# A change to a kernel

A Trainium2 kernel in Tile. Each change is traced through the code before it is run; then its result is given, and at the end why.

## The inputs

The reference program's inputs, by name, type and shape:

~~~text
L0_attn_hidden_states: float32 [8, 256, 256]
L0_attn_Wq: float32 [2048, 256]
L0_attn_Wk: float32 [2048, 256]
L0_attn_Wv: float32 [4096, 256]
L0_attn_Wo: float32 [256, 4096]
L0_attn_Wq_conv: float32 [2048, 128, 4]
L0_attn_bq_conv: float32 [2048]
L0_attn_Wk_conv: float32 [2048, 128, 4]
L0_attn_bk_conv: float32 [2048]
L0_attn_Wg: float32 [16, 256]
L0_attn_bg: float32 [16]
L0_attn_Wb: float32 [16, 256]
L0_attn_bb: float32 [16]
L0_ffn_gate_w: float32 [256, 7]
L0_ffn_expert_bias: float32 [7]
L0_ffn_shared_w1: float32 [1, 256, 256]
L0_ffn_shared_w2: float32 [1, 128, 256]
L0_ffn_routed_w1: float32 [7, 256, 256]
L0_ffn_routed_w2: float32 [7, 128, 256]
L1_attn_w_qkv: float32 [768, 256]
L1_attn_w_swiglu: float32 [2048, 256]
L1_attn_w_out: float32 [256, 1024]
L1_ffn_gate_w: float32 [8, 256]
L1_ffn_w1: float32 [8, 176, 256]
L1_ffn_w2: float32 [8, 176, 256]
L1_ffn_w3: float32 [8, 256, 176]
L1_ffn_sw1: float32 [352, 256]
L1_ffn_sw2: float32 [352, 256]
L1_ffn_sw3: float32 [256, 352]
L2_attn_wq: float32 [256, 256]
L2_attn_bq: float32 [256]
L2_attn_wk: float32 [256, 256]
L2_attn_bk: float32 [256]
L2_attn_wv: float32 [256, 256]
L2_attn_bv: float32 [256]
L2_attn_wo: float32 [256, 256]
L2_attn_bo: float32 [256]
L2_ffn_Wsh_up: float32 [2, 256, 128]
L2_ffn_Wsh_down: float32 [2, 128, 256]
L2_ffn_Wrt_up: float32 [16, 256, 128]
L2_ffn_Wrt_down: float32 [16, 128, 256]
L2_ffn_W_router: float32 [256, 16]
L3_attn_Wq: float32 [16, 256]
L3_attn_Wk: float32 [16, 256]
L3_attn_Wog: float32 [256, 256]
L3_attn_Wig: float32 [256, 256]
L3_attn_g_weight: float32 [256]
L3_ffn_W_router: float32 [8, 256]
L3_ffn_W_sgate: float32 [1, 256]
L3_ffn_Ws_gate_up: float32 [256, 1408]
L3_ffn_Ws_down: float32 [704, 256]
L3_ffn_We_gate_up: float32 [8, 256, 352]
L3_ffn_We_down: float32 [8, 176, 256]
~~~

## The kernel

This version passes the check below. Parts that the changes do not touch are left out, as marked.

~~~python
from contextlib import ExitStack
import numpy as np
import concourse.bass as bass
import concourse.tile as tile
from concourse import mybir
from concourse._compat import with_exitstack
F32 = mybir.dt.float32
I32 = mybir.dt.int32
AF = mybir.ActivationFunctionType
ALU = mybir.AluOpType
AX = mybir.AxisListType
PSUM = bass.MemoryType.PSUM
DRAM = bass.MemoryType.DRAM
P = 128
B, S, D = 8, 256, 256
T = B * S
NT = T // P
NB = T // 512
# ... lines 19 to 24 stand in the diff
    i = np.arange(P)
    eye = np.eye(P, dtype=np.float32)
    c["ident"] = eye
    c["triu"] = (i[:, None] <= i[None, :]).astype(np.float32)
    c["ones"] = np.ones((P, P), np.float32)
    c["maskneg"] = np.where(i[None, :] <= i[:, None], 0.0, NEG).astype(np.float32)
    c["blk"] = ((i[:, None] <= i[None, :]) & (i[:, None] // 32 == i[None, :] // 32)).astype(np.float32)
    z = np.zeros((P, P), np.float32)
    c["dinit"] = np.concatenate([eye, z, eye, eye, z, eye], 1)
    first = (np.arange(2 * S) % 32 == 0).astype(np.float32)
    c["first"] = np.broadcast_to(first, (P, 2 * S))
    c["later"] = np.broadcast_to(1.0 - first, (P, 2 * S))
    same = (i[:, None] // NT == i[None, :] // NT).astype(np.float32)
    c["same"] = same
# ... lines 39 to 49 stand in the diff
        n += v.shape[1]
    return np.concatenate([np.asarray(v, np.float32) for v in c.values()], 1), at
_CONST, _AT = _constants()
def _kmaj(w):
    return np.ascontiguousarray(w.reshape(KD2, P, -1).transpose(1, 0, 2))
def _up(mats, rows):
    out = np.zeros((P, rows // P, len(mats), KD2, P), np.float32)
    for m, w in enumerate(mats):
        full = np.zeros((D, rows), np.float32)
        full[:, : w.shape[1]] = w
        out[:, :, m] = full.reshape(KD2, P, rows // P, P).transpose(1, 2, 0, 3)
    return out
def _down(w, rows):
    full = np.zeros((rows, D), np.float32)
# ... lines 64 to 72 left out
def _layout(i):
# ... lines 74 to 76 left out
    up = cat([g["L0_ffn_routed_w1"], g["L0_ffn_shared_w1"]], 0)
# ... lines 78 to 122 left out
    a["a3_og"] = _kmaj(g["L3_attn_Wog"].T)
    a["a3_ig"] = _kmaj(g["L3_attn_Wig"].T)
    a["a3_g"] = g["L3_attn_g_weight"].reshape(1, D)
    return {k: np.ascontiguousarray(v) for k, v in a.items()}
class Net:
    def __init__(self, ctx, tc, io):
        self.tc, self.nc, self.io = tc, tc.nc, io
        nc = self.nc
        self.const = ctx.enter_context(tc.tile_pool(name="const", bufs=1))
        self.flow = ctx.enter_context(tc.tile_pool(name="flow", bufs=1))
# ... lines 133 to 145 stand in the diff
            nc.sync.dma_start(t, io["x"][i * P : (i + 1) * P, :])
            self.x.append(t)
# ... lines 148 to 153 stand in the diff
        self.nc.sync.dma_start(t, self.io["const"][:, lo:hi])
        return t
    def load(self, pool, name, parts=1):
        src = self.io[name]
        t = pool.tile(list(src.shape), F32, tag=name, name=name, bufs=1)
        n = src.shape[1]
        step = -(-n // parts)
        for lo in range(0, n, step):
            hi = min(n, lo + step)
            self.nc.sync.dma_start(t[:, lo:hi], src[:, lo:hi])
        return t
    def row(self, pool, name):
# ... lines 166 to 169 left out
    def bank(self, tag, bufs=2):
        return self.psum.tile([P, 512], F32, tag=tag, name=tag, bufs=bufs)
    def rstd(self, out, var, scale, eps):
        nc = self.nc
        nc.vector.tensor_scalar(out, var, scale, eps, ALU.mult, ALU.add)
        nc.scalar.activation(out, out, AF.Sqrt)
        nc.vector.reciprocal(out, out)
    def to_columns(self, tiles, j):
        nc = self.nc
        hT = self.flow.tile([P, KD2, 512], F32, tag=f"hT{j}", name=f"hT{j}")
        for k in range(KD2):
            ps = self.bank("t")
            for q in range(4):
# ... lines 183 to 211 stand in the diff
        n = wr.shape[2]
        ps = self.bank("t")
        for i in range(NT):
            for k in range(KD2):
                nc.tensor.matmul(
                    ps[:, i * n : (i + 1) * n],
                    lhsT=hT[i // 4][:, k, (i % 4) * P : (i % 4 + 1) * P],
                    rhs=wr[:, k, :],
                    start=(k == 0),
                    stop=(k == KD2 - 1),
                )
        lg = pool.tile([P, NT, n], F32, tag="lg", name="lg")
        nc.vector.tensor_copy(lg, ps[:, : NT * n].rearrange("p (i e) -> p i e", e=n))
        return lg
    def softmax(self, pool, lg, e):
        nc = self.nc
        m = pool.tile([P, NT], F32, tag="r_m", name="r_m")
        nc.vector.tensor_reduce(m, lg, AX.X, ALU.max)
        p = pool.tile([P, NT, e], F32, tag="r_p", name="r_p")
        nc.vector.tensor_tensor(p, lg, m.unsqueeze(2).to_broadcast([P, NT, e]), ALU.subtract)
        nc.scalar.activation(p, p, AF.Exp)
        s = pool.tile([P, NT], F32, tag="r_s", name="r_s")
        nc.vector.tensor_reduce(s, p, AX.X, ALU.add)
        nc.vector.reciprocal(s, s)
        nc.vector.tensor_tensor(p, p, s.unsqueeze(2).to_broadcast([P, NT, e]), ALU.mult)
        return p
    def top2(self, pool, p, e, out):
        nc = self.nc
        prio = self.c[f"prio{e}"].rearrange("p (i e) -> p i e", e=e)
        full = [P, NT, e]
        sel = []
        cur = p
        for n in range(2):
            m = pool.tile([P, NT], F32, tag="r_m", name="r_m")
            nc.vector.tensor_reduce(m, cur, AX.X, ALU.max)
            eq = pool.tile(full, F32, tag=f"r_eq{n}", name=f"r_eq{n}")
# ... lines 248 to 252 left out
            if n == 0:
                cur = pool.tile(full, F32, tag="r_cur", name="r_cur")
# ... lines 255 to 257 left out
    def rows_of(self, pool, w, n):
        nc = self.nc
        out = []
        for lo in range(0, n * NT, P):
            r = min(P, n * NT - lo)
            ps = self.bank("t")
            nc.tensor.transpose(ps[:r, :P], w[:, lo : lo + r], self.c["ident"])
            t = pool.tile([P, P], F32, tag="r_rows", name="r_rows")
            nc.vector.tensor_copy(t[:r, :], ps[:r, :P])
            out.append((lo, r, t))
        return out
    def by_token(self, rows, n):
        d = self.dram.tile([n * NT, P], F32, tag="wt", name="wt")
# ... lines 271 to 451 stand in the diff
    def glu_block(self, pool, hT, j, up, dn, func, weights, scale, gate=None):
        nc = self.nc
        nch, nm = up.shape[1], up.shape[2]
        mids = []
        for c in range(nch):
            ps = []
            for m in range(nm):
                t = self.bank("up", 4)
                for k in range(KD2):
                    nc.tensor.matmul(t, lhsT=up[:, c, m, k, :], rhs=hT[:, k, :], start=(k == 0), stop=(k == KD2 - 1))
                ps.append(t)
            mid = pool.tile([P, 512], F32, tag="mid", name="mid", bufs=nch + 4)
# ... lines 464 to 485 left out
def _moe_rows(d, e, width, shared=None):
    def of(c):
        out, lo = [], 0
        while lo < P:
# ... lines 490 to 496 left out
            lo = hi
        return out
    return of
def ffn0(net, w, fill=None):
    nc, tc = net.nc, net.tc
    with tc.tile_pool(name="f0", bufs=2, reuse_waits="tile") as pool:
        hT = net.normed()
        E, R = 7, 7 * NT
        lg = net.logits(pool, hT, w["f0_r"])
# ... lines 506 to 513 left out
        junk = pool.tile([R, P], F32, tag="junk", name="junk", bufs=1)
# ... lines 515 to 519 left out
        for bit in range(29, -1, -1):
            nc.vector.tensor_scalar(cand.bitcast(I32), thr.bitcast(I32), 1 << bit, None, ALU.bitwise_or)
            cnt = pool.tile([R, 1], F32, tag="cnt", name="cnt")
            nc.vector.tensor_scalar(junk, sc, cand[:, 0:1], None, ALU.is_ge, ALU.add, accum_out=cnt)
            hit = pool.tile([R, 1], F32, tag="hit", name="hit")
            nc.vector.scalar_tensor_tensor(hit, total(cnt, "same"), CAP - 0.5, cand, ALU.is_ge, ALU.mult)
# ... lines 526 to 530 left out
        above = pool.tile([R, P], F32, tag="above", name="above", bufs=1)
# ... lines 532 to 537 left out
        nc.vector.tensor_scalar(room, total(n_above, "same"), -1.0, float(CAP), ALU.mult, ALU.add)
        before = pool.tile([R, 1], F32, tag="before_n", name="before_n", bufs=1)
        nc.vector.tensor_copy(before, total(n_equal, "before"))
# ... lines 541 to 545 left out
        wt = pool.tile([R, P], F32, tag="wt_sb", name="wt_sb", bufs=1)
# ... lines 547 to 549 left out
class ValueOut:
    HK = 16
    def __init__(self, net, keep, pool):
        self.net, self.pool = net, pool
        self.vo = keep.tile([P, self.HK, KD2, D], F32, tag="vo", name="vo", bufs=1)
        self.at = 0
        self.ws = {}
    def fetch(self, h):
        for n in "vo":
            t = self.pool.tile([P, 2, D], F32, tag=f"w{n}", name=f"w{n}", bufs=3)
            self.net.nc.sync.dma_start(t, self.net.io[f"a0_{n}"][h])
            self.ws[n, h] = t
    def step(self):
        if self.at == KD2 * self.HK:
            return
        nc = self.net.nc
        h, k = divmod(self.at, KD2)
        self.at += 1
        if h == 0 and k == 0:
            self.fetch(0)
            self.fetch(1)
        if k == 0 and h + 2 < self.HK:
            self.fetch(h + 2)
        ps = self.net.bank("up", 4)
        for vb in range(2):
            nc.tensor.matmul(
                ps[:, :D],
                lhsT=self.ws["v", h][:, vb, k * P : (k + 1) * P],
                rhs=self.ws["o", h][:, vb, :],
                start=(vb == 0),
                stop=(vb == 1),
            )
        nc.scalar.copy(self.vo[:, h, k, :], ps[:, :D])
# ... lines 583 to 585 left out
def attn0(net, vo):
    nc, tc = net.nc, net.tc
    HK = 16
    with tc.tile_pool(name="a0", bufs=2, reuse_waits="tile") as pool:
        hT = net.normed()
# ... lines 591 to 594 left out
        gb = pool.tile([32, T], F32, tag="gb", name="gb", bufs=1)
        for j in range(NB):
            ps = net.bank("t")
            for k in range(KD2):
                nc.tensor.matmul(ps[:32, :], lhsT=wgb[:, k, :], rhs=hT[j][:, k, :], start=(k == 0), stop=(k == KD2 - 1))
            nc.scalar.activation(gb[:, j * 512 : (j + 1) * 512], ps[:32, :], AF.Sigmoid, bias=bgb[:, 0:1])
        dec = pool.tile([HK, B, 384], F32, tag="dec", name="dec", bufs=1)
        beta = gb[:HK, :].rearrange("p (b t) -> p b t", b=B)
        nc.vector.tensor_copy(dec[:, :, 0:256], beta)
        nc.vector.tensor_copy(dec[:, :, 256:384], beta[:, :, 128:256])
        nc.vector.memset(dec[:, :, 0:1], 0.0)
# ... lines 606 to 611 stand in the diff
        gate = pool.tile([P, NT, 32], F32, tag="gate", name="gate", bufs=1)
        nc.vector.tensor_copy(gate, ps.rearrange("p (i n) -> p i n", n=32))
        pads = []
        for n in range(4):
            t = pool.tile([P, 2, 259], F32, tag=f"pad{n}", name=f"pad{n}", bufs=1)
            nc.gpsimd.memset(t, 0.0)
            pads.append(t)
# ... lines 619 to 644 left out
        before = None
        for h in range(HK):
# ... lines 647 to 652 left out
            for j in range(NB):
# ... lines 654 to 686 left out
                for n in "qk":
# ... lines 688 to 693 left out
                            start=(tap == 0),
                            stop=(tap == 3),
                        )
                    t = pool.tile([P, 512], F32, tag=f"{n}T", name=f"{n}T")
                    nc.scalar.activation(t, pc, AF.Silu, bias=bias[n][:, h : h + 1])
# ... lines 699 to 722 stand in the diff
    nc, tc = net.nc, net.tc
    EPS = 1.1920929e-07
    with tc.tile_pool(name="a1", bufs=2, reuse_waits="tile") as pool:
        wqkv = net.load(pool, "a1_qkv", parts=2)
        up = net.load(pool, "a1_up", parts=4)
        dn = net.load(pool, "a1_dn", parts=2)
        triu = net.constant(pool, "triu")
        ones = net.constant(pool, "ones")
        with tc.tile_pool(name="a1k", bufs=1, reuse_waits="tile") as keep:
            rows = net.normed(keep)
            qkv, rr = [], []
            for j in range(NB):
                ss = pool.tile([P, 4], F32, tag="ss", name="ss")
                scaled = []
                for q in range(4):
                    h, x = rows[j][q], net.x[4 * j + q]
                    nc.gpsimd.tensor_tensor(x, x, h, ALU.add)
                    junk = pool.tile([P, D], F32, tag="junk", name="junk")
# ... lines 741 to 746 left out
                hT = net.to_columns(scaled, j)
                r = keep.tile([P, 8], F32, tag=f"r{j}", name=f"r{j}")
                for q in range(4):
# ... lines 750 to 761 left out
                    for n in range(2):
                        junk = pool.tile([P, D], F32, tag="junk", name="junk")
# ... lines 764 to 771 left out
            for j in range(NB):
                outs = []
                last = None
                for q in range(4):
# ... lines 776 to 779 left out
                    eq = pool.tile([P, D], F32, tag="eq", name="eq")
# ... lines 781 to 784 left out
                    if i % 2:
                        nc.tensor.matmul(cum, lhsT=ones, rhs=last, start=True, stop=False)
                    nc.tensor.matmul(cum, lhsT=triu, rhs=wf, start=(i % 2 == 0), stop=True)
                    last = wf
                    nc.vector.tensor_scalar(eq, eq, 1.0, None, ALU.add)
                    nc.vector.scalar_tensor_tensor(eq, cum[:, D:], 1e-6, eq, ALU.add, ALU.mult)
                    nc.vector.reciprocal(eq, eq)
                    y = pool.tile([P, D], F32, tag="yv", name="yv", bufs=5)
                    nc.vector.tensor_tensor(y, cum[:, :D], eq, ALU.mult)
                    outs.append(y)
                yT.append(net.to_columns(outs, j))
# ... lines 796 to 802 stand in the diff
    V = HD + 1
    def __init__(self, net, pool, keep):
        self.net, self.nc, self.pool = net, net.nc, pool
        nc = self.nc
        self.maskneg = net.constant(keep, "maskneg")
        lo, hi = _AT["ones"]
        one = net.io["const"][0:8, lo:hi].unsqueeze(1).to_broadcast([8, 2 * self.NC, P])
        self.sets = []
        for n in range(2):
            t = {}
            for k, shape in (
                ("qs", [P, self.NC, S]),
                ("ks", [P, self.NC, S]),
                ("qm", [P, self.NC, 2, S]),
                ("km", [P, self.NC, 2, S]),
            ):
                t[k] = keep.tile(shape, F32, tag=f"{k}{n}", name=f"{k}{n}")
                nc.gpsimd.memset(t[k], 0.0)
            nc.sync.dma_start(t["ks"].rearrange("r c (h t) -> r (c h) t", h=2)[8:P:16], one)
            self.sets.append(t)
        self.qd = net.dram.tile([256, T], F32, tag="qd", name="qd", bufs=1)
        self.kd = net.dram.tile([256, T], F32, tag="kd", name="kd", bufs=1)
        self.v = []
        for i in range(NT):
            t = keep.tile([P, 32 * self.V + 32], F32, tag=f"v{i}", name=f"v{i}")
            nc.gpsimd.memset(t, 1.0)
            self.v.append(t)
        self.p0, self.p1, self.mx, self.o = {}, {}, {}, {}
    def load(self, b):
        t = self.sets[b % 2]
        for src, whole, masked in ((self.qd, "qs", "qm"), (self.kd, "ks", "km")):
            by = src.rearrange("(c p g r) t -> p g r c t", c=self.NC, p=2, g=4)
            for p in range(2):
                for g in range(4):
                    lo = 32 * g + 16 * p
# ... lines 838 to 840 left out
    def first(self, unit, r):
# ... lines 842 to 847 left out
        ps = self.net.bank("a", 3)
        half, i = divmod(r, 6)
        g = 2 * half + i % 2
        rows = slice(32 * g, 32 * g + 32)
# ... lines 852 to 872 left out
        nc.vector.tensor_reduce(out, by, AX.X, ALU.min, negate=True)
    def turn(self, unit):
        nc = self.nc
        b, ch = divmod(unit, 2)
        t = self.sets[b % 2]
        mx = self.mx.pop(unit).rearrange("q u c p g -> q u (c p g)")
        ps = self.net.bank("t")
        for u in range(2):
            nc.tensor.transpose(ps[:16, u * P : (u + 1) * P], mx[:, u, :], self.net.c["ident"])
        nm = self.pool.tile([16, S], F32, tag="nm", name="nm", bufs=3)
        nc.scalar.copy(nm, ps[:16, :S])
        for cc in range(2):
            for p in range(2):
                n = 8 * cc + 4 * p
                nc.sync.dma_start(t["qm"][16 * p + 8 : P : 32, 2 * ch + cc, p, :], nm[n : n + 4, :])
# ... lines 888 to 891 left out
        ps = self.net.bank("b", 3)
        half, i = divmod(r, 6)
        g = 2 * half + i % 2
        rows = slice(32 * g, 32 * g + 32)
# ... lines 896 to 924 left out
    def values(self, unit, cc):
        nc = self.nc
        b, ch = divmod(unit, 2)
        c = 2 * ch + cc
        po = self.net.bank("t").rearrange("r (p q) -> r p q", p=2)
        for p in range(2):
            for half in range(2):
                for g in range(4):
                    h = 8 * c + 4 * p + g
                    lhsT = self.v[2 * b + half][:, h * self.V : h * self.V + 32]
                    rows = slice(32 * g, 32 * g + 32)
                    if half == 0:
                        nc.tensor.matmul(po[rows, p, :], lhsT=lhsT, rhs=self.p0[unit, cc, g][:, p, :], start=True, stop=False)
                    else:
                        nc.tensor.matmul(
                            po[rows, p, P:S], lhsT=lhsT, rhs=self.p1[unit, g][:, 2 * cc + p, :], start=False, stop=True
                        )
        oc = self.pool.tile([P, 2, S], F32, tag="oc", name="oc")
        nc.scalar.copy(oc, po)
        return oc
# ... lines 945 to 948 left out
        ps = self.net.bank("t")
# ... lines 950 to 952 left out
                nc.tensor.transpose(ps[:, n * P : (n + 1) * P], oc[:, p, u * P : (u + 1) * P], self.net.c["ident"])
# ... lines 954 to 956 left out
        rs = self.pool.tile([P, 16], F32, tag="rs2", name="rs2")
# ... lines 958 to 966 left out
        nc, net = self.nc, self.net
# ... lines 968 to 973 left out
                nc.tensor.transpose(tp[:, n * P : (n + 1) * P], of[:, k * P : (k + 1) * P], net.c["ident"])
# ... lines 975 to 978 left out
        nc, net = self.nc, self.net
# ... lines 980 to 986 left out
def attn2(net):
    nc, tc = net.nc, net.tc
    with (
        tc.tile_pool(name="a2", bufs=2, reuse_waits="tile") as pool,
        tc.tile_pool(name="a2k", bufs=1, reuse_waits="tile") as keep,
    ):
        ht = HeadTiles(net, pool, keep)
        wt = {n: net.load(keep, f"a2_{n}") for n in "qkvo"}
        bias = {n: net.load(keep, f"a2_b{n}") for n in "qk"}
        bv, bo = net.row(keep, "a2_bv"), net.row(keep, "a2_bo")
        hT = net.normed()
# ... lines 998 to 1028 left out
        def values(unit, cc, t):
            oc = ht.values(unit, cc)
            at(t + 3, lambda: ht.divide(unit, cc, oc))
            if unit % 2 and cc:
                at(t + 5, lambda: columns(unit // 2, t + 5))
# ... lines 1034 to 1036 left out
        with tc.manual_schedule(engines={mybir.EngineType.PE}):
# ... lines 1038 to 1054 left out
def attn3(net):
    nc, tc = net.nc, net.tc
    CH = 32
    NC = S // CH
    with (
        tc.tile_pool(name="a3", bufs=2, reuse_waits="tile") as pool,
        tc.tile_pool(name="a3k", bufs=1, reuse_waits="tile") as keep,
# ... lines 1062 to 1066 left out
        first, later = net.constant(keep, "first"), net.constant(keep, "later")
        rows = net.normed(keep)
        hT = [net.to_columns(rows[j], j) for j in range(NB)]
        full = [P, 2, S]
# ... lines 1071 to 1086 left out
        flat = "p g t -> p (g t)"
        a = keep.tile(full, F32, tag="a", name="a")
        nc.scalar.activation(a, k, AF.Sigmoid, scale=-1.0)
# ... lines 1090 to 1112 left out
                nc.tensor.transpose(ps[:, :P], ku[:, g, u * P : (u + 1) * P], net.c["ident"])
# ... lines 1114 to 1119 left out
        zero = keep.tile([P, D], F32, tag="zero", name="zero")
# ... lines 1121 to 1164 left out
                junk = pool.tile([P, D], F32, tag="junk", name="junk")
# ... lines 1166 to 1170 left out
                nc.tensor.transpose(tp[:, kk * P : (kk + 1) * P], o[:, i, kk * P : (kk + 1) * P], net.c["ident"])
# ... lines 1172 to 1192 left out
def kernel_body(ctx: ExitStack, tc: tile.TileContext, io, out: bass.AP):
    nc = tc.nc
    net = Net(ctx, tc, io)
    for layer in range(4):
        with tc.tile_pool(name=f"l{layer}", bufs=1, reuse_waits="tile") as pool:
# ... lines 1198 to 1208 left out
            with ExitStack() as fused:
                for step in range(3):
                    with tc.tile_pool(name="psum", bufs=2, space=PSUM, reuse_waits="tile") as net.psum:
# ... lines 1212 to 1239 left out
~~~

## The check

Each version is built for the chip and then run in the instruction-level simulator with its race detector on. The run must end, and the outputs must be finite and agree with the reference within bounds. A version can fail by a data race, a semaphore race, a deadlock, NaN or inf, wrong values, a read of memory that it has not written, or a refusal by the build. The simulator fills memory that was never written with NaN and refuses most reads of bytes that still belong to an earlier tile. Tile gives a tile its slot at its first write; tiles of one tag take their slots in the order in which the code first writes them, while other ready work may be reordered; a deadlock over slots is found when the kernel is built.

## Change 1, to the kernel above

~~~diff
--- before.py
+++ after.py
@@ -19,6 +19,7 @@
 KD2 = D // P
 CAP = T // 7
 NEG = -1.0e30
+ROW = D + 2
 TILES = {e: (2 * T + e * (P - 1)) // P for e in (8, 16)}
 def _constants():
     c = {}
@@ -39,11 +40,16 @@
     c["before"] = same * (i[:, None] < i[None, :])
     c["below"] = (i[:, None] < i[None, :]).astype(np.float32)
     c["steps"] = np.broadcast_to(128.0 * np.arange(16), (P, 16))
+    c["ids"] = np.arange(NT)[None, :] * P + i[:, None]
+    c["junk"] = 2.0 * T + i[:, None]
+    c["later4"] = np.broadcast_to(np.tile(np.arange(4) > 0, 16), (P, 64))
     for e in (8, 16):
-        c[f"keep{e}"] = np.broadcast_to(np.tile(np.arange(NT) > 0, e), (P, e * NT))
+        c[f"base{e}"] = np.broadcast_to(float(T) * np.arange(e), (P, e))
         c[f"slot{e}"] = np.broadcast_to(np.repeat(np.arange(TILES[e]), e), (P, TILES[e] * e))
+        c[f"at{e}"] = np.broadcast_to(128.0 * np.arange(TILES[e]), (P, TILES[e]))
     for e in (7, 8, 16):
-        c[f"prio{e}"] = np.broadcast_to(np.tile(e - np.arange(e), NT), (P, NT * e))
+        n = NT if e == 7 else 4
+        c[f"prio{e}"] = np.broadcast_to(np.tile(e - np.arange(e), n), (P, n * e))
     at, n = {}, 0
     for k, v in c.items():
         at[k] = (n, n + v.shape[1])
@@ -133,13 +139,9 @@
         self.small = ctx.enter_context(tc.tile_pool(name="small", bufs=2))
         self.dram = ctx.enter_context(tc.tile_pool(name="dram", bufs=2, space=DRAM))
         self.psum = None
-        self.uid = 0
-        self.sent = self.dram.tile([max(TILES.values()) * P, D], F32, tag="sent", name="sent", bufs=1)
-        self.back = self.dram.tile([max(TILES.values()) * P, D], F32, tag="back", name="back", bufs=1)
-        zero = self.const.tile([P, D], F32, tag="zero", name="zero")
-        nc.vector.memset(zero, 0.0)
-        for s in range(max(TILES.values())):
-            nc.gpsimd.dma_start(self.sent[s * P : (s + 1) * P, :], zero)
+        self.passes = 0
+        self.sent = self.dram.tile([16 * T, ROW], F32, tag="sent", name="sent", bufs=1)
+        self.back = self.dram.tile([2 * T + P, D], F32, tag="back", name="back", bufs=1)
         self.x = []
         for i in range(NT):
             t = self.flow.tile([P, D], F32, tag=f"x{i}", name=f"x{i}")
@@ -148,6 +150,13 @@
         self.c = {}
         for k in ("ident", "prio7", "prio8", "prio16"):
             self.c[k] = self.constant(self.const, k)
+    def clear(self, pool, after):
+        nc = self.nc
+        zero = pool.tile([P, 4, ROW], F32, tag="zero", name="zero", bufs=1)
+        nc.vector.memset(zero, 0.0)
+        with self.tc.issue_after(after.ins):
+            for lo in range(0, 16 * T, 512):
+                nc.gpsimd.dma_start(self.sent[lo : lo + 512, :].rearrange("(q p) d -> p q d", p=P), zero)
     def constant(self, pool, name):
         lo, hi = _AT[name]
         t = pool.tile([P, hi - lo], F32, tag=f"c_{name}", name=f"c_{name}", bufs=1)
@@ -183,29 +192,31 @@
                 nc.tensor.transpose(ps[:, q * P : (q + 1) * P], tiles[q][:, k * P : (k + 1) * P], self.c["ident"])
             (nc.vector.tensor_copy if k == 0 else nc.scalar.copy)(hT[:, k, :], ps)
         return hT
+    def norm_block(self, j, tiles):
+        nc = self.nc
+        mv = self.small.tile([P, 4, 2], F32, tag="mv", name="mv")
+        for q in range(4):
+            st = self.small.tile([P, 6], F32, tag="st", name="st")
+            nc.vector.bn_stats(st, self.x[4 * j + q])
+            nc.vector.bn_aggr(mv[:, q, :], st)
+        rs = self.small.tile([P, 4], F32, tag="rs", name="rs")
+        self.rstd(rs, mv[:, :, 1], 1.0, 1e-5)
+        for q in range(4):
+            nc.vector.tensor_scalar(
+                tiles[q], self.x[4 * j + q], mv[:, q, 0:1], rs[:, q : q + 1], ALU.subtract, ALU.mult
+            )
     def normed(self, keep=None):
-        nc = self.nc
         out = []
         for j in range(NB):
-            mv = self.small.tile([P, 4, 2], F32, tag="mv", name="mv")
-            for q in range(4):
-                st = self.small.tile([P, 6], F32, tag="st", name="st")
-                nc.vector.bn_stats(st, self.x[4 * j + q])
-                nc.vector.bn_aggr(mv[:, q, :], st)
-            rs = self.small.tile([P, 4], F32, tag="rs", name="rs")
-            self.rstd(rs, mv[:, :, 1], 1.0, 1e-5)
             tiles = []
             for q in range(4):
                 if keep is None:
                     h = self.small.tile([P, D], F32, tag="h", name="h", bufs=5)
                 else:
                     h = keep.tile([P, D], F32, tag=f"h{4 * j + q}", name=f"h{4 * j + q}")
-                nc.vector.tensor_scalar(h, self.x[4 * j + q], mv[:, q, 0:1], rs[:, q : q + 1], ALU.subtract, ALU.mult)
                 tiles.append(h)
-            if keep is None:
-                out.append(self.to_columns(tiles, j))
-            else:
-                out.append(tiles)
+            self.norm_block(j, tiles)
+            out.append(self.to_columns(tiles, j) if keep is None else tiles)
         return out
     def logits(self, pool, hT, wr):
         nc = self.nc
@@ -271,181 +282,6 @@
         for lo, r, t in rows:
             self.nc.sync.dma_start(d[lo : lo + r, :], t[:r, :])
         return d.rearrange("(e i) t -> e (i t)", i=NT)
-    def route(self, pool, lg, e, const):
-        nc = self.nc
-        full = [P, NT, e]
-        n = TILES[e]
-        p = self.softmax(pool, lg, e)
-        prio = self.c[f"prio{e}"].rearrange("p (i e) -> p i e", e=e)
-        wt = pool.tile([P, 2, NT], F32, tag="r_wt", name="r_wt", bufs=1)
-        sel = pool.tile([P, 2, NT, e], F32, tag="r_sel", name="r_sel", bufs=1)
-        m = pool.tile([P, NT], F32, tag="r_m", name="r_m")
-        cur = p
-        for k in range(2):
-            eq = sel[:, k]
-            nc.vector.tensor_reduce(wt[:, k, :], cur, AX.X, ALU.max)
-            nc.vector.tensor_tensor(eq, cur, wt[:, k, :].unsqueeze(2).to_broadcast(full), ALU.is_equal)
-            nc.vector.tensor_tensor(eq, eq, prio, ALU.mult)
-            nc.vector.tensor_reduce(m, eq, AX.X, ALU.max)
-            nc.vector.tensor_tensor(eq, eq, m.unsqueeze(2).to_broadcast(full), ALU.is_equal)
-            if k == 0:
-                cur = pool.tile(full, F32, tag="r_cur", name="r_cur", bufs=1)
-                nc.vector.scalar_tensor_tensor(cur, eq, -2.0, p, ALU.mult, ALU.add)
-        both = pool.tile(full, F32, tag="r_both", name="r_both", bufs=1)
-        nc.vector.tensor_tensor(both, sel[:, 0], sel[:, 1], ALU.add)
-        flat = both.rearrange("p i e -> p (i e)")
-        total, before = self.bank("t"), self.bank("t")
-        nc.tensor.matmul(total[:, : NT * e], lhsT=const["ones"], rhs=flat, start=True, stop=True)
-        nc.tensor.matmul(before[:, : NT * e], lhsT=const["below"], rhs=flat, start=True, stop=True)
-        by_e = total[:, : NT * e].rearrange("p (i e) -> p e i", e=e)
-        cnt = pool.tile([P, e], F32, tag="r_cnt", name="r_cnt", bufs=1)
-        nc.vector.tensor_reduce(cnt, by_e, AX.X, ALU.add)
-        over = pool.tile([P, e, 16], F32, tag="r_over", name="r_over", bufs=1)
-        nc.vector.tensor_tensor(
-            over, cnt.unsqueeze(2).to_broadcast([P, e, 16]), const["steps"].unsqueeze(1).to_broadcast([P, e, 16]), ALU.is_gt
-        )
-        tiles = pool.tile([P, e], F32, tag="r_tiles", name="r_tiles", bufs=1)
-        nc.vector.tensor_reduce(tiles, over, AX.X, ALU.add)
-        end = pool.tile([P, e], F32, tag="r_end", name="r_end", bufs=1)
-        nc.vector.tensor_tensor_scan(end, const["ones"][:, :e], tiles, 0.0, ALU.mult, ALU.add)
-        add = pool.tile([P, e, NT], F32, tag="r_add", name="r_add", bufs=1)
-        nc.vector.tensor_copy(add[:, :, 1:], by_e[:, :, : NT - 1])
-        nc.vector.tensor_tensor(add[:, :, 0], end, tiles, ALU.subtract)
-        nc.vector.tensor_scalar(add[:, :, 0], add[:, :, 0], float(P), None, ALU.mult)
-        at = pool.tile([P, e, NT], F32, tag="r_at", name="r_at", bufs=1)
-        nc.vector.tensor_tensor_scan(
-            at.rearrange("p e i -> p (e i)"), const[f"keep{e}"], add.rearrange("p e i -> p (e i)"), 0.0, ALU.mult, ALU.add
-        )
-        pos = pool.tile(full, F32, tag="r_pos", name="r_pos", bufs=1)
-        nc.vector.tensor_tensor(
-            pos, at.rearrange("p e i -> p i e"), before[:, : NT * e].rearrange("p (i e) -> p i e", e=e), ALU.add
-        )
-        nc.vector.tensor_tensor(sel, sel, pos.unsqueeze(1).to_broadcast([P, 2, NT, e]), ALU.mult)
-        slot_f = pool.tile([P, 2, NT], F32, tag="r_slot_f", name="r_slot_f", bufs=1)
-        nc.vector.tensor_reduce(slot_f, sel, AX.X, ALU.add)
-        slot = pool.tile([P, 2, NT], I32, tag="r_slot", name="r_slot", bufs=1)
-        nc.vector.tensor_copy(slot, slot_f)
-        past = pool.tile([1, n, e], F32, tag="r_past", name="r_past", bufs=1)
-        nc.vector.tensor_tensor(
-            past,
-            end[0:1].unsqueeze(1).to_broadcast([1, n, e]),
-            const[f"slot{e}"][0:1].rearrange("p (s e) -> p s e", e=e),
-            ALU.is_le,
-        )
-        which_f = pool.tile([1, n], F32, tag="r_which_f", name="r_which_f", bufs=1)
-        nc.vector.tensor_reduce(which_f, past, AX.X, ALU.add)
-        nc.vector.tensor_scalar(which_f, which_f, float(e - 1), None, ALU.min)
-        which = pool.tile([1, n], I32, tag="r_which", name="r_which", bufs=1)
-        nc.vector.tensor_copy(which, which_f)
-        nc.vector.tensor_scalar(wt, wt, 0.5, None, ALU.mult)
-        return slot, wt, which
-    def experts(self, pool, rows, hT, lg, e, w, n, width, func, const, shared):
-        nc, tc = self.nc, self.tc
-        slot, wt, which = self.route(pool, lg, e, const)
-        up, dn = w[f"{n}_eup"], w[f"{n}_edn"]
-        two = up.shape[3] == 2 * width
-        parts, r = dn.shape[2], dn.shape[0]
-        nt = TILES[e]
-        sent, back = self.sent[: nt * P, :], self.back[: nt * P, :]
-        group = f"{n}{self.uid}"
-        self.uid += 1
-        for i in range(NT):
-            for k in range(2):
-                ins = nc.gpsimd.indirect_dma_start(
-                    out=sent,
-                    out_offset=bass.IndirectOffsetOnAxis(ap=slot[:, k, i : i + 1], axis=0),
-                    in_=rows[i],
-                    in_offset=None,
-                )
-                tc.declare_no_dep(ins.ins, group=group, reason="distinct slots")
-                tc.add_to_no_dep_group(group, ins.ins)
-        for j in range(NB):
-            shared(j)
-        G = 4
-        got, hs, mids, acts, whiches = {}, {}, {}, {}, {}
-        def fetch(s):
-            if s % G == 0:
-                q = min(G, nt - s)
-                t = pool.tile([P, G, D], F32, tag="got", name="got", bufs=3)
-                nc.sync.dma_start(t[:, :q, :], sent[s * P : (s + q) * P, :].rearrange("(q p) d -> p q d", p=P))
-                for u in range(q):
-                    got[s + u] = t[:, u, :]
-        def turn(s):
-            ps = self.bank("t")
-            for k in range(KD2):
-                nc.tensor.transpose(ps[:, k * P : (k + 1) * P], got[s][:, k * P : (k + 1) * P], self.c["ident"])
-            t = pool.tile([P, KD2, P], F32, tag="hs", name="hs", bufs=3)
-            nc.vector.tensor_copy(t, ps[:, : KD2 * P].rearrange("p (k t) -> p k t", k=KD2))
-            hs[s] = t
-        def expert_of(s):
-            if s % 8 == 0:
-                q = min(8, nt - s)
-                _, values = nc.values_load_multi_w_load_instructions(
-                    which[0:1, s : s + q],
-                    engines=[mybir.EngineType.PE],
-                    min_val=0,
-                    max_val=e - 1,
-                    skip_runtime_bounds_check_because="a count of experts, at most e - 1",
-                )
-                for u in range(q):
-                    whiches[s + u] = values[u]
-            return whiches[s]
-        def first(s):
-            x = expert_of(s)
-            ps = self.bank("up", 4)
-            ncol = up.shape[3]
-            for k in range(KD2):
-                nc.tensor.matmul(
-                    ps[:, :ncol], lhsT=hs[s][:, k, :], rhs=up[:, bass.ds(x, 1), k, :], start=(k == 0), stop=(k == KD2 - 1)
-                )
-            mid = pool.tile([P, width], F32, tag="emid", name="emid", bufs=3)
-            if two:
-                act = pool.tile([P, width], F32, tag="eact", name="eact", bufs=3)
-                nc.scalar.activation(act, ps[:, :width], func)
-                nc.vector.tensor_tensor(mid, act, ps[:, width:ncol], ALU.mult)
-            else:
-                nc.scalar.activation(mid, ps[:, :width], func)
-            mids[s] = mid
-        def flip(s):
-            ps = self.bank("t")
-            for c in range(parts):
-                nc.tensor.transpose(ps[:r, c * P : (c + 1) * P], mids[s][:, c * r : (c + 1) * r], self.c["ident"])
-            t = pool.tile([r, parts, P], F32, tag="midT", name="midT", bufs=3)
-            nc.scalar.copy(t, ps[:r, : parts * P].rearrange("p (c t) -> p c t", c=parts))
-            acts[s] = t
-        def second(s):
-            x = whiches[s]
-            y = self.bank("y")
-            for c in range(parts):
-                nc.tensor.matmul(
-                    y[:, :D], lhsT=acts[s][:, c, :], rhs=dn[:, bass.ds(x, 1), c, :], start=(c == 0), stop=(c == parts - 1)
-                )
-            t = pool.tile([P, D], F32, tag="res", name="res", bufs=4)
-            nc.vector.tensor_copy(t, y[:, :D])
-            nc.sync.dma_start(back[s * P : (s + 1) * P, :], t)
-        for s in range(nt + 3):
-            if s == 0:
-                fetch(0)
-            if s + 4 < nt:
-                fetch(s + 4)
-            if s < nt:
-                turn(s)
-            if 0 <= s - 1 < nt:
-                first(s - 1)
-            if 0 <= s - 2 < nt:
-                flip(s - 2)
-            if 0 <= s - 3 < nt:
-                second(s - 3)
-        for i in range(NT):
-            for k in range(2):
-                t = pool.tile([P, D], F32, tag="mine", name="mine", bufs=6)
-                nc.gpsimd.indirect_dma_start(
-                    out=t,
-                    out_offset=None,
-                    in_=back,
-                    in_offset=bass.IndirectOffsetOnAxis(ap=slot[:, k, i : i + 1], axis=0),
-                )
-                nc.vector.scalar_tensor_tensor(self.x[i], t, wt[:, k, i : i + 1], self.x[i], ALU.mult, ALU.add)
     def glu(self, pool, hT, up, dn, func, weights=None, scale=1.0):
         for j in range(NB):
             self.glu_block(pool, hT[j], j, up, dn, func, weights, scale)
@@ -606,6 +442,8 @@
         nc.vector.memset(dec[:, :, 256:257], 0.0)
         dd = net.dram.tile([HK, B * 384], F32, tag="dd", name="dd")
         nc.sync.dma_start(dd, dec.rearrange("p b t -> p (b t)"))
+        mark = pool.tile([HK, 1], F32, tag="mark", name="mark", bufs=1)
+        net.clear(pool, nc.gpsimd.tensor_copy(mark, gb[:HK, T - 1 : T]))
         ps = net.bank("t")
         for i in range(NT):
             nc.tensor.transpose(ps[:, i * 32 : (i + 1) * 32], gb[:, i * P : (i + 1) * P], net.c["ident"][:32, :32])
@@ -699,24 +537,280 @@
                     cols[n] = t
                 before = (h, j, cols, decay, v)
         outputs(*before[:2], scores(*before[2:4]), before[4])
-def sparse(net, w, n, e, width, func, gated=False):
+class Sparse:
+    def __init__(self, net, pool, keep, w, n, e, width, func):
+        self.net, self.nc, self.tc, self.pool, self.keep = net, net.nc, net.tc, pool, keep
+        self.w, self.n, self.e, self.width, self.func = w, n, e, width, func
+        names = ("ones", "below", "steps", "ids", "junk", "later4", f"base{e}", f"slot{e}", f"at{e}")
+        self.const = {k: net.constant(keep, k) for k in names}
+        nc = self.nc
+        net.passes += 1
+        self.stamp = float(net.passes * T)
+        self.rows = keep.tile([P, NT, ROW], F32, tag="rows", name="rows")
+        nc.vector.tensor_scalar(self.rows[:, :, 0], self.const["ids"], self.stamp, None, ALU.add)
+        self.wt = keep.tile([P, 2, NT], F32, tag="wt", name="wt")
+        self.junk = keep.tile([P, 2], F32, tag="junkrow", name="junkrow")
+        nc.vector.tensor_copy(self.junk[:, 0:1], self.const["junk"])
+        nc.vector.tensor_scalar(self.junk[:, 1:2], self.const["junk"], self.stamp, None, ALU.add)
+        self.run = self.const[f"base{e}"]
+        self.hT = []
+        self.lg = keep.tile([P, NT, w[f"{n}_r"].shape[2]], F32, tag="lg", name="lg")
+        self.got, self.dest, self.hs, self.mids, self.midT, self.reg = {}, {}, {}, {}, {}, {}
+    def front(self, j):
+        nc, net, e = self.nc, self.net, self.e
+        tiles = [self.rows[:, 4 * j + q, 1 : D + 1] for q in range(4)]
+        net.norm_block(j, tiles)
+        hT = net.to_columns(tiles, j)
+        self.hT.append(hT)
+        wr = self.w[f"{self.n}_r"]
+        n = wr.shape[2]
+        ps = net.bank("t")
+        for q in range(4):
+            for k in range(KD2):
+                nc.tensor.matmul(
+                    ps[:, q * n : (q + 1) * n],
+                    lhsT=hT[:, k, q * P : (q + 1) * P],
+                    rhs=wr[:, k, :],
+                    start=(k == 0),
+                    stop=(k == KD2 - 1),
+                )
+        lg = self.lg[:, 4 * j : 4 * j + 4, :]
+        nc.vector.tensor_copy(lg, ps[:, : 4 * n].rearrange("p (q e) -> p q e", e=n))
+        self.route(j, lg[:, :, :e])
+    def tile(self, shape, tag, dtype=F32, bufs=2):
+        return self.pool.tile(shape, dtype, tag=tag, name=tag, bufs=bufs)
+    def route(self, j, lg):
+        nc, e = self.nc, self.e
+        full = [P, 4, e]
+        def wide(t):
+            return t.unsqueeze(2).to_broadcast(full)
+        m = self.tile([P, 4], "r_m")
+        nc.vector.tensor_reduce(m, lg, AX.X, ALU.max)
+        p = self.tile(full, "r_p")
+        nc.vector.tensor_tensor(p, lg, wide(m), ALU.subtract)
+        nc.scalar.activation(p, p, AF.Exp)
+        nc.vector.tensor_reduce(m, p, AX.X, ALU.add)
+        nc.vector.reciprocal(m, m)
+        nc.vector.tensor_tensor(p, p, wide(m), ALU.mult)
+        prio = self.net.c[f"prio{e}"].rearrange("p (q e) -> p q e", e=e)
+        sel = self.tile([P, 2, 4, e], "r_sel")
+        cur = p
+        for k in range(2):
+            eq, wt = sel[:, k], self.wt[:, k, 4 * j : 4 * j + 4]
+            nc.vector.tensor_reduce(wt, cur, AX.X, ALU.max)
+            nc.vector.tensor_tensor(eq, cur, wide(wt), ALU.is_equal)
+            nc.vector.tensor_tensor(eq, eq, prio, ALU.mult)
+            m = self.tile([P, 4], "r_m")
+            nc.vector.tensor_reduce(m, eq, AX.X, ALU.max)
+            nc.vector.tensor_tensor(eq, eq, wide(m), ALU.is_equal)
+            if k == 0:
+                nc.vector.tensor_copy(self.rows[:, 4 * j : 4 * j + 4, D + 1], m)
+                cur = self.tile(full, "r_cur")
+                nc.vector.scalar_tensor_tensor(cur, eq, -2.0, p, ALU.mult, ALU.add)
+        both = self.tile(full, "r_both")
+        nc.vector.tensor_tensor(both, sel[:, 0], sel[:, 1], ALU.add)
+        flat = both.rearrange("p q e -> p (q e)")
+        ps = self.net.bank("t")
+        n = 4 * e
+        nc.tensor.matmul(ps[:, 0:n], lhsT=self.const["ones"], rhs=flat, start=True, stop=True)
+        nc.tensor.matmul(ps[:, 256 : 256 + n], lhsT=self.const["below"], rhs=flat, start=True, stop=True)
+        total = ps[:, 0:n].rearrange("p (q e) -> p e q", e=e)
+        before = ps[:, 256 : 256 + n].rearrange("p (q e) -> p q e", e=e)
+        add = self.tile([P, e, 4], "r_add")
+        nc.vector.tensor_copy(add[:, :, 1:4], total[:, :, 0:3])
+        nc.vector.tensor_copy(add[:, :, 0], self.run)
+        at = self.tile([P, e, 4], "r_at")
+        nc.vector.tensor_tensor_scan(
+            at.rearrange("p e q -> p (e q)"), self.const["later4"][:, :n], add.rearrange("p e q -> p (e q)"), 0.0, ALU.mult, ALU.add
+        )
+        pos = self.tile(full, "r_pos")
+        nc.vector.tensor_tensor(pos, at.rearrange("p e q -> p q e"), before, ALU.add)
+        nc.vector.tensor_tensor(sel, sel, pos.unsqueeze(1).to_broadcast([P, 2, 4, e]), ALU.mult)
+        slot_f = self.tile([P, 2, 4], "r_slot_f")
+        nc.vector.tensor_reduce(slot_f, sel, AX.X, ALU.add)
+        slot = self.tile([P, 2, 4], "r_slot", I32)
+        nc.vector.tensor_copy(slot, slot_f)
+        run = self.tile([P, e], "r_run")
+        nc.vector.tensor_tensor(run, at[:, :, 3], total[:, :, 3], ALU.add)
+        self.run = run
+        for q in range(4):
+            for k in range(2):
+                self.scatter("to", self.net.sent, slot[:, k, q : q + 1], self.rows[:, 4 * j + q, :])
+    def scatter(self, what, out, index, in_):
+        group = f"{what}{self.net.passes}"
+        ins = self.nc.gpsimd.indirect_dma_start(
+            out=out, out_offset=bass.IndirectOffsetOnAxis(ap=index, axis=0), in_=in_, in_offset=None
+        ).ins
+        self.tc.declare_no_dep(ins, group=group, reason="distinct rows")
+        self.tc.add_to_no_dep_group(group, ins)
+    def tables(self):
+        nc, e = self.nc, self.e
+        n = TILES[e]
+        cnt = self.tile([P, e], "r_cnt", bufs=1)
+        nc.vector.tensor_tensor(cnt, self.run, self.const[f"base{e}"], ALU.subtract)
+        over = self.tile([P, e, 16], "r_over", bufs=1)
+        nc.vector.tensor_tensor(
+            over,
+            cnt.unsqueeze(2).to_broadcast([P, e, 16]),
+            self.const["steps"].unsqueeze(1).to_broadcast([P, e, 16]),
+            ALU.is_gt,
+        )
+        tiles = self.tile([P, e], "r_tiles", bufs=1)
+        nc.vector.tensor_reduce(tiles, over, AX.X, ALU.add)
+        end = self.tile([P, e], "r_end", bufs=1)
+        nc.vector.tensor_tensor_scan(end, self.const["ones"][:, :e], tiles, 0.0, ALU.mult, ALU.add)
+        past = self.tile([P, n, e], "r_past", bufs=1)
+        nc.vector.tensor_tensor(
+            past,
+            end.unsqueeze(1).to_broadcast([P, n, e]),
+            self.const[f"slot{e}"].rearrange("p (s e) -> p s e", e=e),
+            ALU.is_le,
+        )
+        which_f = self.tile([P, n], "r_which_f", bufs=1)
+        nc.vector.tensor_reduce(which_f, past, AX.X, ALU.add)
+        nc.vector.tensor_scalar(which_f, which_f, float(e - 1), None, ALU.min)
+        self.less = self.tile([P, n], "r_less", bufs=1)
+        nc.vector.tensor_scalar(self.less, which_f, -1.0, float(e), ALU.mult, ALU.add)
+        which = self.tile([P, n], "r_which", I32, bufs=1)
+        nc.vector.tensor_copy(which, which_f)
+        nc.vector.tensor_tensor(past, past, tiles.unsqueeze(1).to_broadcast([P, n, e]), ALU.mult)
+        row_f = self.tile([P, n], "r_row_f", bufs=1)
+        nc.vector.tensor_reduce(row_f, past, AX.X, ALU.add)
+        nc.vector.scalar_tensor_tensor(row_f, row_f, -float(P), self.const[f"at{e}"], ALU.mult, ALU.add)
+        nc.vector.scalar_tensor_tensor(row_f, which_f, float(T), row_f, ALU.mult, ALU.add)
+        nc.vector.tensor_scalar(row_f, row_f, float(e * T - P), None, ALU.min)
+        row = self.tile([P, n], "r_row", I32, bufs=1)
+        nc.vector.tensor_copy(row, row_f)
+        self.which, self.row = which, row
+    def loaded(self, table, engine, s, limit):
+        lo = s - s % 8
+        key = (engine, lo)
+        if key not in self.reg:
+            _, self.reg[key] = self.nc.values_load_multi_w_load_instructions(
+                table[0:1, lo : min(lo + 8, TILES[self.e])],
+                engines=[engine],
+                min_val=0,
+                max_val=limit,
+                skip_runtime_bounds_check_because="within the experts and their slots, as made above",
+            )
+        return self.reg[key][s - lo]
+    G = 4
+    def fetch(self, s):
+        nc, nt = self.nc, TILES[self.e]
+        if s % self.G:
+            return
+        q = min(self.G, nt - s)
+        t = self.tile([P, self.G, ROW], "got", bufs=3)
+        for u in range(q):
+            row = self.loaded(self.row, mybir.EngineType.SP, s + u, self.e * T - P)
+            nc.sync.dma_start(t[:, u, :], self.net.sent[bass.ds(row, P), :])
+        number = t[:, :q, 0]
+        m = self.tile([P, self.G], "d_m", bufs=3)
+        nc.vector.tensor_tensor(m[:, :q], t[:, :q, D + 1], self.less[:, s : s + q], ALU.not_equal)
+        nc.vector.scalar_tensor_tensor(m[:, :q], m[:, :q], float(T), number, ALU.mult, ALU.add)
+        has = self.tile([P, self.G], "d_has", bufs=3)
+        nc.vector.tensor_scalar(has[:, :q], number, self.stamp, None, ALU.is_ge)
+        nc.vector.scalar_tensor_tensor(m[:, :q], m[:, :q], self.junk[:, 1:2], has[:, :q], ALU.subtract, ALU.mult)
+        dest = self.tile([P, self.G], "d_dest", I32, bufs=4)
+        nc.vector.tensor_scalar(dest[:, :q], m[:, :q], self.junk[:, 0:1], None, ALU.add)
+        for u in range(q):
+            self.got[s + u] = t[:, u, 1 : D + 1]
+            self.dest[s + u] = dest[:, u : u + 1]
+    def turn(self, s):
+        nc = self.nc
+        ps = self.net.bank("t")
+        got = self.got.pop(s)
+        for k in range(KD2):
+            nc.tensor.transpose(ps[:, k * P : (k + 1) * P], got[:, k * P : (k + 1) * P], self.net.c["ident"])
+        t = self.tile([P, KD2, P], "hs", bufs=3)
+        nc.vector.tensor_copy(t, ps[:, : KD2 * P].rearrange("p (k t) -> p k t", k=KD2))
+        self.hs[s] = t
+    def expert(self, s):
+        return self.loaded(self.which, mybir.EngineType.PE, s, self.e - 1)
+    def first(self, s):
+        nc, up, width = self.nc, self.w[f"{self.n}_eup"], self.width
+        x = self.expert(s)
+        ps = self.net.bank("up", 4)
+        ncol = up.shape[3]
+        hs = self.hs.pop(s)
+        for k in range(KD2):
+            nc.tensor.matmul(
+                ps[:, :ncol], lhsT=hs[:, k, :], rhs=up[:, bass.ds(x, 1), k, :], start=(k == 0), stop=(k == KD2 - 1)
+            )
+        mid = self.tile([P, width], "emid", bufs=3)
+        if ncol == 2 * width:
+            act = self.tile([P, width], "eact", bufs=3)
+            nc.scalar.activation(act, ps[:, :width], self.func)
+            nc.vector.tensor_tensor(mid, act, ps[:, width:ncol], ALU.mult)
+        else:
+            nc.scalar.activation(mid, ps[:, :width], self.func)
+        self.mids[s] = mid
+    def flip(self, s):
+        nc, dn = self.nc, self.w[f"{self.n}_edn"]
+        parts, r = dn.shape[2], dn.shape[0]
+        ps = self.net.bank("t")
+        mid = self.mids.pop(s)
+        for c in range(parts):
+            nc.tensor.transpose(ps[:r, c * P : (c + 1) * P], mid[:, c * r : (c + 1) * r], self.net.c["ident"])
+        t = self.tile([r, parts, P], "midT", bufs=3)
+        nc.scalar.copy(t, ps[:r, : parts * P].rearrange("p (c t) -> p c t", c=parts))
+        self.midT[s] = t
+    def second(self, s):
+        nc, dn = self.nc, self.w[f"{self.n}_edn"]
+        parts = dn.shape[2]
+        x = self.expert(s)
+        y = self.net.bank("y")
+        midT = self.midT.pop(s)
+        for c in range(parts):
+            nc.tensor.matmul(
+                y[:, :D], lhsT=midT[:, c, :], rhs=dn[:, bass.ds(x, 1), c, :], start=(c == 0), stop=(c == parts - 1)
+            )
+        t = self.tile([P, D], "res", bufs=5)
+        nc.vector.tensor_copy(t, y[:, :D])
+        self.scatter("back", self.net.back, self.dest.pop(s), t)
+    def experts(self):
+        nt = TILES[self.e]
+        for s in range(-4, nt + 3):
+            if 0 <= s + 4 < nt:
+                self.fetch(s + 4)
+            for step, late in ((self.turn, 0), (self.first, 1), (self.flip, 2), (self.second, 3)):
+                if 0 <= s - late < nt:
+                    step(s - late)
+    def combine(self, j):
+        nc, net = self.nc, self.net
+        for k in range(2):
+            t = self.tile([P, 4, D], "mine", bufs=3)
+            lo = k * T + j * 512
+            nc.sync.dma_start(t, net.back[lo : lo + 512, :].rearrange("(q p) d -> p q d", p=P))
+            for q in range(4):
+                i = 4 * j + q
+                nc.vector.scalar_tensor_tensor(net.x[i], t[:, q, :], self.wt[:, k, i : i + 1], net.x[i], ALU.mult, ALU.add)
+def sparse(net, w, n, e, width, func, gated=False, ahead=1):
     nc = net.nc
     with (
         net.tc.tile_pool(name=n, bufs=2, reuse_waits="tile") as pool,
         net.tc.tile_pool(name=f"{n}k", bufs=1, reuse_waits="tile") as keep,
     ):
-        const = {k: net.constant(keep, k) for k in ("ones", "below", "steps", f"keep{e}", f"slot{e}")}
-        rows = net.normed(keep)
-        hT = [net.to_columns(rows[j], j) for j in range(NB)]
-        lg = net.logits(pool, hT, w[f"{n}_r"])
+        sp = Sparse(net, pool, keep, w, n, e, width, func)
+        for j in range(NB):
+            sp.front(j)
+        sp.tables()
+        nc.vector.tensor_scalar(sp.wt, sp.wt, 0.5, None, ALU.mult)
         gate = None
         if gated:
             gate = keep.tile([P, NT], F32, tag="sgate", name="sgate")
-            nc.scalar.activation(gate, lg[:, :, e], AF.Sigmoid)
+            nc.scalar.activation(gate, sp.lg[:, :, e], AF.Sigmoid)
             nc.vector.tensor_scalar(gate, gate, 0.5, None, ALU.mult)
         def shared(j):
-            net.glu_block(pool, hT[j], j, w[f"{n}_up"], w[f"{n}_dn"], func, None, 0.5, gate)
-        net.experts(pool, [t for r in rows for t in r], hT, lg[:, :, :e], e, w, n, width, func, const, shared)
+            net.glu_block(pool, sp.hT[j], j, w[f"{n}_up"], w[f"{n}_dn"], func, None, 0.5, gate)
+        with net.tc.manual_schedule(engines={mybir.EngineType.PE}):
+            for j in range(ahead):
+                shared(j)
+            sp.experts()
+            for j in range(ahead, NB):
+                shared(j)
+        for j in range(NB):
+            sp.combine(j)
 def ffn1(net, w):
     sparse(net, w, "f1", 8, 176, AF.Silu)
 def attn1(net):
@@ -796,7 +890,7 @@
         with tc.tile_pool(name="a1g", bufs=2, reuse_waits="tile") as mids:
             net.glu(mids, yT, up, dn, AF.Silu)
 def ffn2(net, w):
-    sparse(net, w, "f2", 16, P, AF.Gelu)
+    sparse(net, w, "f2", 16, P, AF.Gelu, ahead=2)
 class HeadTiles:
     NH, HD, NC, NA = 32, 8, 4, 12
     LAG = 6
~~~

### Trace

1. Hunks in order.
- Constants: `ROW = 258`; new `ids`, `junk` (2T+p), `later4`, `base{e}`, `at{e}`; `keep{e}` removed; `prio8` and `prio16` shrink to 4 blocks.
- `Net.__init__`: `sent` becomes [32768, 258], `back` [4224, 256]; the zero fill leaves.
- `clear`: tag `zero` [P,4,258], 64 GpSimd DMAs over `sent`.
- `norm_block` is split out of `normed`.
- `route` and `experts` are removed.
- `attn0`: tile `mark`, call to `clear`.
- `Sparse`: `rows` [P,16,258], routing per block, scatters into `sent` and `back`, register-addressed fetches on SP, manual PE order; banks `t`, `up`, `y`.
- `ffn2`: `ahead=2`.

2. Constants. `route` uses `full = [P, 4, e]` with `prio{e}` of width 4e, and `later4[:, :n]` with n ≤ 64; both match. `top2` still wants [P,NT,e], which only `prio7` has; its callers are left out. `TILES[8] = 5112//128 = 39`, `TILES[16] = 6128//128 = 47`, the widths of `slot{e}` and `at{e}`.

3. Is `sent` written before it is read? `range(0, 16*T, 512)` covers rows 0 to 32767, all 258 columns, and the slices are Tile-tracked writes. The layer order is left out; by name `attn0` belongs to layer 0 and the sparse blocks to later layers. `tensor_copy(mark, gb[:HK, T-1:T])` is SBUF to SBUF, legal on GpSimd. The fill is complete.

4. Who writes `rows`? Column 0 comes from `ids + stamp`, columns 1 to 256 from `norm_block`, column 257 from `tensor_copy(self.rows[:, 4*j:4*j+4, D+1], m)` at k = 0. All three precede the scatters of block j. The offset of one fp32 element is 4-byte aligned. No unwritten byte leaves for `sent`.

5. PSUM in `route`. Two single matmuls with `start=True` write columns 0:n and 256:256+n of one bank. The Trainium skill, "PSUM — Partial Sum Buffer", states that the first-matmul flag clears the written bits and leaves the data, so `total` survives. `pos` and `run` each take one PSUM input. Banks: `t` 2, `up` 4, `y` 2, which is 8 as before.

6. Slots in `sent`. The scan gives `at[e,0] = run`, `at[e,q] = at[e,q-1] + total[e,q-1]`, and `run = at[:,:,3] + total[:,:,3]`. At j = 0 `run` is `T*e`, so slot = 2048·expert + rank, with rank below 2048. Group `to{n}` truly writes distinct rows. `r_run` has 2 slots: block j+1 reads run j and writes the other one.

7. Tables. For s below the tile total, `which` counts `end <= s`, the sum of `past*tiles` is that expert's first tile, and row = 2048·which + 128·(s − start). With tiles 5,4,… slot 6 gives which = 1, row 2048+128. For s at or above the total, all of `past` is 1, `which` is clamped to e−1, and row = 2048(e−1) + 128·(s − total). The first spare slot therefore fetches the last expert's first tile a second time. Expert and `less` are still right, so the same values go to the same `back` rows twice.

8. Destinations. Column 257 holds e − first choice and `less` is e − which, so `not_equal` marks the second choice and adds T. With `has = 1`: (T·second + stamp + id − junk − stamp) + junk = T·second + id. Zero rows and rows of earlier passes have a number below `stamp`, so `has = 0` and dest = 4096 + p. Rows 0 to 4095 of `back` are all written before `combine` reads them, and inside one DMA the 128 indices are unique. The values come out right.

9. Slots under the manual PE order. `got` has 3 slots: `fetch(12)` at s = 8 needs group 0, freed by `turn(3)`. `d_dest` has 4: group 0 is last read by `second(3)` at s = 6, and `fetch(16)` comes at s = 12. `hs`, `emid`, `midT` live one step with 3 slots. The last group has q = 3 (39−36, 47−44) and only `[:, :q]` is touched. Each wait points to earlier code, so no cycle forms.

10. Removed waits. The old `nc.sync.dma_start(back[s*P:(s+1)*P, :], t)` wrote disjoint slices. It is replaced by `self.scatter("back", self.net.back, self.dest.pop(s), t)`, which calls `declare_no_dep(ins, group=group, reason="distinct rows")`. Are those rows distinct across scatters? `c["junk"] = 2.0 * T + i[:, None]` has no term in s, and `back` holds only `P` spare rows. Every partly filled tile writes row 4096+p for each empty partition p. An expert's last tile is partial unless its count is a multiple of 128, so row 4223 is written by nearly every expert's last tile. Spare slots beyond the last expert's tiles write all 128 junk rows. The claim of distinct rows is false here.

11. Does anything else order these writes? The `res` tag has 5 slots, so the copy for s+5 waits on scatter s; `d_dest` reuse reaches four groups further. Scatters fewer than five apart have no such link. The Trainium skill, "DMA: Bandwidth & Descriptors", states that DMAs on the same queue or engine are not ordered and only a completion-semaphore wait orders them, so the common GpSimd queue does not help. For e = 16, 4096 rows over 16 experts average 256, two or three tiles each: partial tiles sit about s = 2, 5, 7, … apart by less than five. For e = 8 the average is four or five tiles, and the spare slots repeat rows of the last expert from a similar distance, so a clash there is likely too. Two unordered DMA writes reach the same DRAM bytes.

12. Remaining places. `sp.wt` is halved after all four `route` calls have read it and before `combine`. `sp.lg[:, :, e]` is written in full by `front`. `shared(j)` and `combine(j)` both add to `net.x[i]` under Tile's tracking, after `norm_block` has read it. `bass.ds(row, P)` is clamped to `e*T − P`, inside `sent`. SBUF growth is small: about 4 KiB in `a0`, 6 KiB for `mine`; the totals cannot be formed. On register pressure from the SP loads the Trainium skill does not say.

13. Weighing. No build refusal, deadlock, unwritten read or wrong value follows from the printed lines. The write-after-write overlap on `back`, on junk rows 4096 to 4223 and on the repeated rows of the last expert, does not depend on the schedule: the dependency was dropped by declaration and no semaphore covers near neighbours. The output would be right, so the version passes only if the detector honours that declaration. The forecast is a data race in DRAM between two `back` scatters, at the latest in the 16-expert layer.

Verdict before the run: it fails with a data race (chance of passing: 33 in 100).

### Result

The version failed with a data race.

~~~text
RaceCondition: Single-core race (core 0)
WRITE(back_67) without proper synchronization with prior op WRITE(back_67) that updates DMASW0_49 to 224, but this WRITE only waited on DMASW0_49 >= 208. Both are SDMA packets (numbered per (queue, engine) ring, over the whole run, in the order their producers registered them): prior is packet #104 on SWDGE queue 0 (qPoolDynamic) engine 13; current is packet #108 on SWDGE queue 0 (qPoolDynamic) engine 13: same ring (engine 13), but no packet from #104 up to (not including) #108 carries DMB or WB, and a bit on the later packet itself orders nothing before it. Remedy: DMB or WB on the earlier pa [cut]
Prior Instruction I-7704 :  PL DMACopy wait:S[DVE_49]>=1273 out=[dt.float32@back_67_set:[[256, 4224], [1, 256]]] in=[dt.float32@res_7700_set:[[256, 128], [1, 256]], dt.int32@d_dest_7473_set:[[4, 128], [1, 1]], R[Pool_last_index_7702]] queue=qPoolDynamic mode=Copy oob_is_err=True cce_op=AluOpType.bypass single_packet=False ant_dge_precooked=False  update:S[DMASW0_49]+=16
Current Instruction I-7834 :  PL DMACopy wait:S[DVE_49]>=1290 out=[dt.float32@back_67_set:[[256, 4224], [1, 256]]] in=[dt.float32@res_7830_set:[[256, 128], [1, 256]], dt.int32@d_dest_7586_set:[[4, 128], [1, 1]], R[Pool_last_index_7832]] queue=qPoolDynamic mode=Copy oob_is_err=True cce_op=AluOpType.bypass single_packet=False ant_dge_precooked=False  update:S[DMASW4_49]+=16
~~~

## Trying a fix

Step 10 found it: the scatters I-7704 and I-7834 both write `back_67`, and I-7834 waited for DMASW0_49 >= 208, not 224. The message is cut after the remedy. A repair must order all `back` scatters, since spare slots repeat real rows besides the junk rows; `to` rows stay distinct.

~~~diff
--- before.py
+++ after.py
@@ -642,6 +642,7 @@
             out=out, out_offset=bass.IndirectOffsetOnAxis(ap=index, axis=0), in_=in_, in_offset=None
         ).ins
-        self.tc.declare_no_dep(ins, group=group, reason="distinct rows")
-        self.tc.add_to_no_dep_group(group, ins)
+        if what == "to":
+            self.tc.declare_no_dep(ins, group=group, reason="distinct rows")
+            self.tc.add_to_no_dep_group(group, ins)
     def tables(self):
         nc, e = self.nc, self.e
~~~

Without the declaration, Tile sees each scatter write all of `back` and makes it wait for the previous one's full completion count, so junk rows and repeated rows are written in order. Every new edge points to earlier code, so no cycle over `res` or `d_dest` arises, and no space is added. The remaining risk is a second race that this one hid, at the dynamic reads of `sent` or in a later pass. Chance of passing: 82 in 100.

The patched version passed the check.

The run confirms that tracked waits between the `back` scatters end the race; the patched version was not run on a chip. The patch cures the fault but orders more than needed: scatters to disjoint token rows wait as well, so the overlap of `back` writes is given up. The spare slots still fetch and compute the last expert's tiles. Junk rows of their own for each slot, and a spare block of `P` zero rows in `sent` for the spare slots to fetch, would make the rows distinct and could restore the overlap. So the sentence before the patch, that a repair must order all `back` scatters, is too strict: it need only order the scatters that share a row, or give them distinct rows.

## Why change 1 failed

The rule is in the message and in the Trainium skill, "DMA: Bandwidth & Descriptors": a shared ring does not order two writes. The earlier kernel wrote `back[s * P : (s + 1) * P, :]`, which are disjoint slices.

By the code only the checker objects: `combine` reads rows 0 to 4095, so the junk rows are never read, and the rows below 4096 that are written twice get equal values.

The trace in hindsight. The trace's forecast was right. Step 10 decided it by finding no slot term in `junk`, and step 11 showed that `res` leaves near scatters unordered.

Step 2 is false in "the widths of `slot{e}` and `at{e}`": 39 and 47 are the widths of `at{e}`, while `slot{e}` is 312 and 752 wide.

The first result settles the doubt of step 13: the detector does not excuse the declaration. It leaves unnamed which of the two overlaps was met. The patched version orders both, so its pass does not tell them apart either.

Step 2 rested on left-out lines for the callers of `top2`, and step 3 for the layer order. The positions "s = 2, 5, 7" in step 11 were a guess.

To carry over. Where indirect scatters are put in a no-dependency group as "distinct rows", compute the destination index for padding partitions and spare slots as well. A dump row shared by several DMAs that no wait orders is a double write that the race detector reports, even if nothing reads the row.
